# A change to a kernel

A Trainium2 kernel in raw Bass. Each change is traced through the code before it is run; then its result is given, and at the end why.

## The inputs

From the reference program:

~~~python
kernel_name = 'mk_xattn_ffn_d1_seqx_r4_4917d7'
~~~

The reference program's inputs, by name, type and shape:

~~~text
x: float32 [16, 256, 256]
ctx_768: float32 [16, 256, 192]
L0_xattn_w_q: float32 [256, 1024]
L0_xattn_w_k: float32 [192, 1024]
L0_xattn_w_v: float32 [192, 1024]
L0_xattn_w_o: float32 [1024, 256]
L0_xattn_b_o: float32 [256]
L0_ffn_router_w: float32 [256, 8]
L0_ffn_router_b: float32 [8]
L0_ffn_w1: float32 [8, 256, 1024]
L0_ffn_b1: float32 [8, 1024]
L0_ffn_w2: float32 [8, 1024, 256]
L0_ffn_b2: float32 [8, 256]
~~~

## The kernel

This version passes the check below. Parts that the changes do not touch are left out, as marked.

~~~python
from contextlib import ExitStack
import concourse.bass as bass
from concourse import mybir
F32 = mybir.dt.float32
F32R = mybir.dt.float32r
BF16 = mybir.dt.bfloat16
I32 = mybir.dt.int32
ALU = mybir.AluOpType
ACT = mybir.ActivationFunctionType
AX = mybir.AxisListType
P = 128
B, S, D = 16, 256, 256
CD = 192
HD = 64
INNER = 1024
PAIRS = INNER // P
ST = S // P
DC = D // P
NE, HID = 8, 1024
HC = HID // P
N = B * S
CAP = -(-N * 5 // (NE * 4))
ET = CAP // P
EPS = 1e-5
SCALE = HD ** -0.5
BIG = 65536.0
ID, GATE = D, D + 1
ROW = D + 1 + NE
HALF = CAP // 2
PERIODS = B * PAIRS // 2
PER_B = PAIRS // 2
UNITS = 4
XRING = 4
TURNS = -(-ET // 2)
TURN_AFTER = (3, 5, 7)
WSPLITS = 4
SPLITS = [(0, 0), (1, 0), (2, 0), (0, 1), (1, 1), (2, 1), (3, 0), (3, 1)]
assert CAP == ET * P and CAP % 2 == 0 and HALF <= 512
def timeline():
    out = [("ln1_stats", 0), ("ctx", 0), ("split", 0), ("ln1", 0), ("split", 1), ("xt", 0), ("q", 0), ("k", 0),
           ("split", 2), ("split", 3)]
    for m in range(PERIODS + 2):
        b, r = divmod(m, PER_B)
        live, turned, more = m < PERIODS, 1 <= m < PERIODS + 1, m + 1 < PERIODS
        if live:
            out += [("scores", m), ("max", m), ("exp0", m), ("exp1", m), ("norm0", m)]
        if m >= 2:
            out += [("pv", m - 2)]
        if live:
            out += [("exp2", m), ("norm1", m)]
        if more:
            out += [("q", m + 1)]
        if turned:
            out += [("turn0", m - 1)]
        if live:
            out += [("exp3", m), ("norm2", m), ("norm3", m)]
        if more:
            out += [("k", m + 1)]
        if turned:
            out += [("turn1", m - 1)]
        out += {0: [("split", 4)], 1: [("split", 5)], 2: [("split", 6)], 3: [("split", 7)]}.get(m, [])
        if b + 1 < B:
            out += {0: [("ln1_stats", b + 1), ("ctx", b + 1)], 1: [("ln1", b + 1)]}.get(r, [])
        if b >= 2:
            out += {1: [("ln2", b - 2)], 2: [("x2t", b - 2)], 3: [("gate", b - 2), ("rank", b - 2)]}.get(r, [])
        if live:
            out += [("v", m)]
        if turned:
            out += [("turn2", m - 1)]
        if r == 1 and b + 1 < B:
            out += [("xt", b + 1)]
        if r == 2 and b >= 1:
            out += [("o", ST * (b - 1))]
        if r == 0 and 2 <= b < B:
            out += [("o", ST * (b - 2) + 1), ("ln2_stats", b - 2)]
        if r == 3 and b == B - 1:
            out += [("o", ST * (b - 1) + 1), ("ln2_stats", b - 1)]
        if b >= 2:
            out += {2: [("logits", b - 2)], 3: [("pos", b - 2), ("slot", b - 2)]}.get(r, [])
        if turned:
            out += [("turn3", m - 1)]
        if b >= 2 and r == 3:
            out += [("pick", b - 2)]
        if m == PERIODS:
            out += [("ln2", B - 2), ("x2t", B - 2), ("logits", B - 2), ("gate", B - 2), ("rank", B - 2)]
        if m == PERIODS + 1:
            out += [("pos", B - 2), ("slot", B - 2), ("pick", B - 2)]
    out = [step for at, step in enumerate(out) if step not in out[:at]]
    out += [("o", ST * B - 2), ("o", ST * B - 1)]
    out += [(stage, B - 1) for stage in ("ln2_stats", "ln2", "x2t", "logits", "gate", "rank", "pos", "slot", "pick")]
    return out
def w_piece(w, cut):
    n = w.shape[1] // (WSPLITS // 2)
    return w[:, cut * n:(cut + 1) * n, :]
TIMELINE = timeline()
WORK_BANKS = 3
WORKS = [(s, n) for s, n in TIMELINE if s in ("xt", "q", "k", "v", "pv", "o", "x2t", "logits", "pos")]
WORK_READ = {"xt": "xt_lo", "q": "q_lo", "k": "k_lo", "v": "v_sb", "pv": "a_lo", "o": "x2", "x2t": "x2t_sb",
             "logits": "biased", "pos": "slots"}
def build(nc, x, ctxt, wq, wk, wv, wo, bo, rw, rb, w1, b1, w2, b2, out):
    es = ExitStack()
    with es:
        sems = {}
        def sem(name):
            if name not in sems:
                sems[name] = es.enter_context(nc.semaphore("s_" + name))
            return sems[name]
        def sb(stack, name, shape, dt=F32):
            return stack.enter_context(nc.sbuf_tensor(name, [P, *shape], dt))
        psum = es.enter_context(nc.psum_tensor("psum", [P, 8, 512], F32))
        table = nc.dram_tensor("slot_table", [NE * CAP, ROW], F32, kind="Internal").ap()
        ident = sb(es, "ident", [P])
        b1t = sb(es, "b1t", [NE, HC])
        first = ExitStack()
        wqh, wql = (sb(first, n, [DC, INNER], F32R) for n in ("wqh", "wql"))
        wkh, wkl = (sb(first, n, [2, INNER], F32R) for n in ("wkh", "wkl"))
        wvh, wvl = (sb(first, n, [2, INNER], F32R) for n in ("wvh", "wvl"))
        rest = ExitStack()
        woh, wol = (sb(rest, n, [PAIRS, D], F32R) for n in ("woh", "wol"))
        xin = sb(rest, "xin", [XRING, ST, D])
        xn = sb(rest, "xn", [ST, D])
        xth, xtl = (sb(rest, n, [2, DC, S], F32R) for n in ("xth", "xtl"))
        c0 = sb(rest, "c0", [2, S])
        c1 = sb(rest, "c1", [2, S])
# ... lines 125 to 129 left out
        v = sb(rest, "v", [2, ST, INNER])
        prob = sb(rest, "prob", [2, UNITS, ST, S])
        probt = sb(rest, "probt", [2, UNITS, ST, S])
        early = ExitStack()
        sb(early, "before_wo", [PAIRS, S])
# ... lines 135 to 140 left out
        row = sb(rest, "row", [2, ST, ROW])
        x2t = sb(rest, "x2t", [DC, S])
        bo_all = sb(rest, "bo_all", [D])
        rwt = sb(rest, "rwt", [DC, NE])
# ... lines 145 to 152 left out
        dumpi = sb(rest, "dumpi", [ET], I32)
        negmax = sb(rest, "negmax", [2, UNITS, ST])
        total = sb(rest, "total", [2, UNITS, ST])
        invtot = sb(rest, "invtot", [2, UNITS, ST])
        stats = sb(rest, "stats", [ST, 6])
        mean_var = {n: sb(rest, n + "_mean_var", [ST, 2]) for n in ("ln1", "ln2")}
        rstd = {n: sb(rest, n + "_rstd", [ST]) for n in ("ln1", "ln2")}
        shifted, newton, power = (sb(rest, n, [ST]) for n in ("shifted", "newton", "power"))
        logit, lexp, gates = (sb(rest, n, [ST, NE]) for n in ("logit", "lexp", "gates"))
        lmax, lsum, linv = (sb(rest, n, [ST]) for n in ("lmax", "lsum", "linv"))
        above, equal = (sb(rest, n, [ST, NE, NE]) for n in ("above", "equal"))
        rank, slot, valid, lowkey, highkey = (sb(rest, n, [ST, NE])
                                              for n in ("rank", "slot", "valid", "lowkey", "highkey"))
        chosen = sb(rest, "chosen", [ST, NE], BF16)
        before = sb(rest, "before", [NE], BF16)
        pick, same = (sb(rest, n, [2, ST]) for n in ("pick", "same"))
        picki = sb(rest, "picki", [2, 2, ST], I32)
        rest.close()
# ... lines 171 to 185 left out
        b2_all = sb(late, "b2_all", [NE, D])
        flat = lambda t: t.rearrange("p a b s -> p (a b s)")
        raw = [v[:, 0, 0, :], v[:, 0, 1, :], flat(prob[:, 1, 0:2, :, :]), flat(probt[:, 1, 0:2, :, :]),
               v[:, 1, 0, :], v[:, 1, 1, :]]
        def pieces(at):
            which, half = SPLITS[at]
            if which == 3:
                part = slice(half * PAIRS // 2, (half + 1) * PAIRS // 2)
                return wo_raw[:, half, :, :], woh[:, part, :], wol[:, part, :]
            cols = slice(half * 512, (half + 1) * 512)
            return (raw[at].rearrange("p (k n) -> p k n", k=2), (wqh, wkh, wvh)[which][:, :, cols],
                    (wql, wkl, wvl)[which][:, :, cols])
        out_rows = out
        block = es.enter_context(nc.Block())
        def all_stored(eng):
            eng.wait_ge(sem("spare_clear"), 16)
            for r in range(2):
                eng.wait_ge(sem(f"x2_out{r}"), 16 * B // 2)
        @block.sync
        def _(sp):
            def load_x(b):
                if b >= XRING:
                    sp.wait_ge(sem("x2"), ST * (b - XRING + 1))
                sp.dma_start(xin[:, b % XRING, :, :], x[b].rearrange("(t p) d -> p t d", p=P))\
                  .then_inc(sem(f"x_in{b % XRING}"), 16)
            def load_ctx(b):
                if b >= 2:
                    sp.wait_ge(sem("ctx"), b - 1)
                cols = slice(b * S, (b + 1) * S)
                sp.dma_start(c0[:, b % 2, :], ctxt[0:P, cols]).then_inc(sem(f"ctx_in{b % 2}"), 16)
                for h in range(2):
                    sp.dma_start(c1[h * HD:(h + 1) * HD, b % 2, :], ctxt[P:CD, cols])\
                      .then_inc(sem(f"ctx_in{b % 2}"), 16)
            def load_piece(at):
                which, half = SPLITS[at]
                w, cols = (wq, wk, wv, wo)[which], slice(half * 512, (half + 1) * 512)
                dst = pieces(at)[0]
                if which == 0:
                    sp.dma_start(dst, w[:, cols].rearrange("(k p) n -> p k n", p=P)).then_inc(sem(f"w_in{at}"), 16)
                elif which == 3:
                    sp.dma_start(dst, w[cols, :].rearrange("(k p) n -> p k n", p=P)).then_inc(sem(f"w_in{at}"), 16)
                else:
                    sp.dma_start(dst[:, 0, :], w[0:P, cols]).then_inc(sem(f"w_in{at}"), 16)
                    for h in range(2):
                        sp.dma_start(dst[h * HD:(h + 1) * HD, 1, :], w[P:CD, cols]).then_inc(sem(f"w_in{at}"), 16)
# ... lines 231 to 263 left out
            def load_w(e):
                if e >= 1:
                    sp.wait_ge(sem("wsplit_hi"), WSPLITS * e)
                    sp.wait_ge(sem("wsplit_lo"), WSPLITS * e)
                sp.dma_start(w1r[:, :, :], w1[e].rearrange("(k p) n -> p k n", p=P)).then_inc(sem("w1_in"), 16)
                sp.dma_start(w2r[:, :, :], w2[e].rearrange("(k p) n -> p k n", p=P)).then_inc(sem("w2_in"), 16)
            def load_rows(e):
                if e >= 2:
                    sp.wait_ge(sem("y"), ET * (e - 1))
                sp.dma_start(rows[:, e % 2, :, :],
                             table[e * CAP:(e + 1) * CAP, :].rearrange("(s p) w -> p s w", p=P))\
                  .then_inc(sem(f"rows_in{e % 2}"), 16)
            load_w(0)
            sp.wait_ge(sem("scatter"), 16 * 2 * ST * B)
            all_stored(sp)
            load_rows(0)
# ... lines 280 to 287 left out
        def _(pool):
            done = [0]
            def link(ins):
                done[0] += 1
                ins.then_inc(sem("pool"), 1)
                pool.wait_ge(sem("pool"), done[0])
            def link_as(name, ins):
                ins.then_inc(sem(name), 1)
                told[name] = told.get(name, 0) + 1
                pool.wait_ge(sem(name), told[name])
            told = {}
# ... lines 299 to 302 left out
            def ctx(b):
                p = b % 2
                pool.wait_ge(sem(f"ctx_in{p}"), 48 * (b // 2 + 1))
                if b >= 2:
                    pool.wait_ge(sem("k"), 4 * (b - 1))
                    pool.wait_ge(sem("v"), 4 * (b - 1))
                link(pool.tensor_copy(c1s[0:HD, p, :], c1[0:HD, p, :]))
                link(pool.tensor_copy(c1t[HD:P, :], c1[HD:P, p, :]))
                link(pool.tensor_copy(c0h[:, p, :], c0[:, p, :]))
                link(pool.tensor_tensor(c1s[HD:P, p, :], c1[HD:P, p, :], c1t[HD:P, :].bitcast(F32), ALU.subtract))
                link_as("ctx", pool.tensor_tensor(c0l[:, p, :], c0[:, p, :], c0h[:, p, :].bitcast(F32),
                                                  ALU.subtract))
            def inverse_root(which, n):
                pool.wait_ge(sem(f"{which}_var"), n + 1)
                if n >= 1:
                    pool.wait_ge(sem(which), n)
                root = rstd[which][:, :]
                link(pool.tensor_scalar(shifted[:, :], mean_var[which][:, :, 1], EPS, None, ALU.add))
                link(pool.tensor_tensor(root, shifted[:, :], power[:, :], ALU.pow))
                link(pool.tensor_tensor(newton[:, :], root, root, ALU.mult))
                link(pool.tensor_tensor(newton[:, :], newton[:, :], shifted[:, :], ALU.mult))
                link(pool.tensor_scalar(newton[:, :], newton[:, :], -0.5, 1.5, ALU.mult, ALU.add))
                link_as(f"{which}_rstd", pool.tensor_tensor(root, root, newton[:, :], ALU.mult))
            def ln1(b):
                pool.wait_ge(sem("const_in"), 48)
                pool.wait_ge(sem("ln1"), b + 1)
                for t in range(ST):
                    link_as("residual", pool.tensor_tensor(xin[:, b % XRING, t, :], xin[:, b % XRING, t, :],
                                                           bo_all[:, :], ALU.add))
            def constants():
                link(pool.memset(upto[:, :], 1.0))
                link(pool.affine_select(out=upto[:, :], in_=upto[:, :], compare_op=ALU.is_ge, fill=0.0, base=0,
                                        pattern=[[1, P]], channel_multiplier=-1))
                link(pool.memset(ones[:, :], 1.0))
                link(pool.memset(before[:, :], 0.0))
                link(pool.memset(lower[:, :, :], 1.0))
                link(pool.affine_select(out=lower[:, :, :], in_=lower[:, :, :], compare_op=ALU.is_gt, fill=0.0,
                                        base=0, pattern=[[1, NE], [-1, NE]], channel_multiplier=0))
                link(pool.iota(slot0i[:, :], pattern=[[CAP, NE]], base=-1, channel_multiplier=0))
                link(pool.iota(dumpi[:, :], pattern=[[P, ET]], base=N, channel_multiplier=1))
                link(pool.iota(toki[:, :], pattern=[[P, ST]], base=0, channel_multiplier=1))
                link(pool.tensor_copy(slot0[:, :], slot0i[:, :]))
                link(pool.tensor_copy(tok[:, :], toki[:, :]))
                link(pool.memset(blank[:, :, :], 0.0))
                link_as("blank", pool.tensor_copy(blank[:, :, ID], dumpi[:, :]))
            def slots(b):
                if b == 0:
                    pool.wait_ge(sem("table_clear"), 16 * NE)
                pool.wait_ge(sem("picks"), b + 1)
                for k in range(2):
                    for t in range(ST):
                        pool.indirect_dma_start(
                            out=table, out_offset=bass.IndirectOffsetOnAxis(ap=picki[:, b % 2, k, t:t + 1], axis=0),
                            in_=row[:, b % 2, t, :], in_offset=None, bounds_check=NE * CAP - 1,
                            oob_is_err=False).then_inc(sem("scatter"), 16)
                pool.wait_ge(sem("scatter"), 16 * 2 * ST * (b + 1))
            did = set()
            for stage, n in TIMELINE:
                if stage == "ctx":
                    ctx(n)
                if stage in ("ln1_stats", "ln2_stats"):
                    inverse_root(stage[:3], n)
                if stage == "ln1":
                    if n == 1 and "c" not in did:
                        did.add("c")
                        constants()
                    ln1(n)
                if stage == "pick":
                    slots(n)
            all_stored(pool)
            for e in range(NE):
                pool.wait_ge(sem("rowi"), e + 1)
                if e >= 1:
                    pool.wait_ge(sem("added"), 16 * ET * e)
                for s in range(ET):
                    pool.wait_ge(sem("y"), ET * e + s + 1)
                    pool.indirect_dma_start(
                        out=out_rows, out_offset=bass.IndirectOffsetOnAxis(ap=rowi[:, e % 2, s:s + 1], axis=0),
                        in_=y[:, e % 2, s, :], in_offset=None, bounds_check=N + CAP - 1, oob_is_err=True,
                        compute_op=ALU.add).then_inc(sem("added"), 16)
        @block.tensor
        def _(pe):
            work = {w: n for n, w in enumerate(WORKS)}
            def bank(stage, n):
                at = work[stage, n]
                if at >= WORK_BANKS:
                    s, m = WORKS[at - WORK_BANKS]
                    pe.wait_ge(sem(WORK_READ[s]), m + 1)
                return psum[:, 5 + at % WORK_BANKS, :]
            def products(dst, terms):
                for j, (lhs, rhs) in enumerate(terms):
                    mm = pe.matmul(dst, lhs, rhs, start=(j == 0), stop=(j == len(terms) - 1))
                return mm
            def xt(b):
                dst = bank("xt", b)
                pe.wait_ge(sem("ln1"), b + 1)
                for k in range(DC):
                    for t in range(ST):
                        mm = pe.transpose(dst[:, k * S + t * P:k * S + (t + 1) * P],
                                          xn[:, t, k * P:(k + 1) * P], ident[:, :])
                mm.then_inc(sem("xt"), 1)
            def q(n):
                b, dst = n // 4, bank("q", n)
                pe.wait_ge(sem("xt_lo"), b + 1)
                if n in (0, 2):
                    pe.wait_ge(sem("split_lo"), 1 if n == 0 else 4)
                for cc in range(2):
                    cols = slice((n % 4 * 2 + cc) * P, (n % 4 * 2 + cc + 1) * P)
                    mm = products(dst[:, cc * S:(cc + 1) * S],
                                  [(w[:, k, cols], a[:, b % 2, k, :]) for k in range(DC)
                                   for w, a in ((wqh, xth), (wqh, xtl), (wql, xth))])
                mm.then_inc(sem("q"), 1)
            def k(n):
                b, dst = n // 4, bank("k", n)
                pe.wait_ge(sem("ctx"), b + 1)
                if n in (0, 2):
                    pe.wait_ge(sem("split_lo"), 2 if n == 0 else 5)
                for cc in range(2):
                    cols = slice((n % 4 * 2 + cc) * P, (n % 4 * 2 + cc + 1) * P)
                    mm = products(dst[:, cc * S:(cc + 1) * S],
                                  [(wkh[:, 0, cols], c0h[:, b % 2, :]), (wkh[:, 0, cols], c0l[:, b % 2, :]),
                                   (wkl[:, 0, cols], c0h[:, b % 2, :]), (wkh[:, 1, cols], c1s[:, b % 2, :]),
                                   (wkl[:, 1, cols], c1s[:, b % 2, :])])
                mm.then_inc(sem("k"), 1)
            def v_(n):
                b, half, t = n // 4, n % 4 // 2, n % 2
                dst = bank("v", n)
                pe.wait_ge(sem("ctx"), b + 1)
                if n in (0, 2):
                    pe.wait_ge(sem("split_lo"), 3 if n == 0 else 6)
                cols, tt = slice(half * 512, half * 512 + 512), slice(t * P, (t + 1) * P)
                products(dst, [(c0h[:, b % 2, tt], wvh[:, 0, cols]), (c0l[:, b % 2, tt], wvh[:, 0, cols]),
                               (c0h[:, b % 2, tt], wvl[:, 0, cols]), (c1s[:, b % 2, tt], wvh[:, 1, cols]),
                               (c1s[:, b % 2, tt], wvl[:, 1, cols])]).then_inc(sem("v"), 1)
            def scores(m):
                pe.wait_ge(sem("q_lo"), m + 1)
                pe.wait_ge(sem("k_lo"), m + 1)
                terms = ((qh, kh), (qh, kl), (ql, kh))
                for cc in range(2):
                    if m >= 1:
                        pe.wait_ge(sem("exp"), UNITS * (m - 1) + 2 * (cc + 1))
                    for qb in range(ST):
                        cols = slice(qb * P, (qb + 1) * P)
                        for j, (a, w) in enumerate(terms):
                            for h in range(2):
                                r = slice(h * HD, (h + 1) * HD)
                                mm = pe.matmul(psum[:, 2 * cc + h, qb * S:(qb + 1) * S], a[r, m % 2, cc, cols],
                                               w[r, m % 2, cc, :], start=(j == 0), stop=(j == len(terms) - 1))
                                if qb == ST - 1 and j == len(terms) - 1:
                                    mm.then_inc(sem("scores"), 1)
            def turn(m, u):
                at = UNITS * m + u
                if at >= 1:
                    pe.wait_ge(sem("probt"), at)
                pe.wait_ge(sem("norm"), at + 1)
                for qb in range(ST):
                    for kb in range(ST):
                        mm = pe.transpose(psum[:, 4, kb * S + qb * P:kb * S + (qb + 1) * P],
                                          prob[:, m % 2, u, qb, kb * P:(kb + 1) * P], ident[:, :])
                mm.then_inc(sem("turn"), 1)
            def pv(m):
                b, c = divmod(2 * m, PAIRS)
                dst = bank("pv", m)
                pe.wait_ge(sem("v_sb"), 4 * b + (2 if c < PAIRS // 2 else 4))
                pe.wait_ge(sem("probt"), UNITS * (m + 1))
                for cc in range(2):
                    for kb in range(ST):
                        for h in range(2):
                            cols = slice((2 * (c + cc) + h) * HD, (2 * (c + cc) + h + 1) * HD)
                            mm = pe.matmul(dst[h * HD:(h + 1) * HD, cc * S:(cc + 1) * S], v[:, b % 2, kb, cols],
                                           probt[:, m % 2, 2 * cc + h, kb, :], start=(kb == 0), stop=(kb == ST - 1))
                mm.then_inc(sem("pv"), 1)
            def o(n):
                b, t = divmod(n, ST)
                dst, tt = bank("o", n), slice(t * P, (t + 1) * P)
                pe.wait_ge(sem("a_lo"), PER_B * (b + 1))
                if n == 0:
                    pe.wait_ge(sem("split_lo"), 8)
                products(dst[:, 0:D], [(a[:, b % 2, c, tt], w[:, c, :]) for c in range(PAIRS)
                                       for a, w in ((ah, woh), (ah, wol), (al, woh))]).then_inc(sem("o"), 1)
            def x2t_(b):
                dst = bank("x2t", b)
                pe.wait_ge(sem("ln2"), b + 1)
                for k in range(DC):
                    for t in range(ST):
                        mm = pe.transpose(dst[:, k * S + t * P:k * S + (t + 1) * P],
                                          row[:, b % 2, t, k * P:(k + 1) * P], ident[:, :])
                mm.then_inc(sem("x2t"), 1)
            def logits(b):
                dst = bank("logits", b)
                pe.wait_ge(sem("x2t_sb"), b + 1)
                for t in range(ST):
                    mm = products(dst[:, t * NE:(t + 1) * NE],
                                  [(x2t[:, k, t * P:(t + 1) * P], rwt[:, k, :]) for k in range(DC)])
                mm.then_inc(sem("logits"), 1)
            def pos(b):
                dst = bank("pos", b)
                pe.wait_ge(sem("chosen"), b + 1)
                products(dst[:, 0:NE], [(upto[:, :], chosen[:, 0, :]), (ones[:, :], before[:, :])])
                products(dst[:, NE:2 * NE], [(upto[:, :], chosen[:, 1, :]), (ones[:, :], chosen[:, 0, :]),
                                             (ones[:, :], before[:, :])]).then_inc(sem("pos"), 1)
            pe.wait_ge(sem("ident"), 1)
            steps = dict(xt=xt, q=q, k=k, v=v_, scores=scores, pv=pv, o=o, x2t=x2t_, logits=logits, pos=pos,
                         turn0=lambda m: turn(m, 0), turn1=lambda m: turn(m, 1), turn2=lambda m: turn(m, 2),
                         turn3=lambda m: turn(m, 3))
            for stage, n in TIMELINE:
                if stage in steps:
                    steps[stage](n)
            def turn_rows(e, u):
                pe.wait_ge(sem(f"rows_in{e % 2}"), 16 * (e // 2 + 1))
                at = TURNS * e + u
                if at >= 2:
                    pe.wait_ge(sem("buf_lo"), at - 1)
                for s in range(2 * u, min(2 * u + 2, ET)):
                    for kk in range(DC):
                        col = (s - 2 * u) * D + kk * P
                        mm = pe.transpose(psum[:, 6 + at % 2, col:col + P],
                                          rows[:, e % 2, s, kk * P:(kk + 1) * P], ident[:, :])
                mm.then_inc(sem("turn_rows"), 1)
# ... lines 522 to 561 left out
        def _(act):
            copy = lambda dst, src, **kw: act.activation(dst, src, ACT.Copy, **kw)
            def work_bank(stage, n):
                return psum[:, 5 + WORKS.index((stage, n)) % WORK_BANKS, :]
            def split(w):
                act.wait_ge(sem(f"w_in{w}"), 48 if SPLITS[w][0] in (1, 2) else 16)
                whole, head, _ = pieces(w)
                copy(head, whole).then_inc(sem("split_hi"), 1)
            def xt(b):
                act.wait_ge(sem("xt"), b + 1)
                if b >= 2:
                    act.wait_ge(sem("q"), 4 * (b - 1))
                copy(xth[:, b % 2, :, :], work_bank("xt", b).rearrange("p (k s) -> p k s", k=DC))\
                    .then_inc(sem("xt_hi"), 1)
            def q(n):
                act.wait_ge(sem("q"), n + 1)
                if n >= 2:
                    act.wait_ge(sem("scores"), 4 * (n - 1))
                copy(qh[:, n % 2, :, :], work_bank("q", n).rearrange("p (c s) -> p c s", c=2), scale=SCALE)\
                    .then_inc(sem("q_hi"), 1)
            def k(n):
                act.wait_ge(sem("k"), n + 1)
                if n >= 2:
                    act.wait_ge(sem("scores"), 4 * (n - 1))
                copy(kh[:, n % 2, :, :], work_bank("k", n).rearrange("p (c s) -> p c s", c=2))\
                    .then_inc(sem("k_hi"), 1)
            def v_(n):
                b, half, t = n // 4, n % 4 // 2, n % 2
                act.wait_ge(sem("v"), n + 1)
                if n in (0, 1, 4):
                    act.wait_ge(sem("split_lo"), {0: 1, 1: 2, 4: 6}[n])
                if b >= 2:
                    act.wait_ge(sem("pv"), PER_B * (b - 1))
                copy(v[:, b % 2, t, half * 512:half * 512 + 512], work_bank("v", n)).then_inc(sem("v_sb"), 1)
            def exps(m, u):
                act.wait_ge(sem("max"), UNITS * m + u + 1)
                if m == 1 and u == 0:
                    act.wait_ge(sem("split_lo"), 3)
                if m >= 2:
                    act.wait_ge(sem("turn"), UNITS * (m - 2) + u + 1)
                for qb in range(ST):
                    last = act.activation(prob[:, m % 2, u, qb, :], psum[:, u, qb * S:(qb + 1) * S], ACT.Exp,
                                          bias=negmax[:, m % 2, u, qb:qb + 1],
                                          accum_out=total[:, m % 2, u, qb:qb + 1])
                last.then_inc(sem("exp"), 1)
            def turn(m, u):
                act.wait_ge(sem("turn"), UNITS * m + u + 1)
                if m == 1 and u == 0:
                    act.wait_ge(sem("split_lo"), 4)
                if m >= 2:
                    act.wait_ge(sem("pv"), m - 1)
                copy(probt[:, m % 2, u, :, :], psum[:, 4, :].rearrange("p (k s) -> p k s", k=ST))\
                    .then_inc(sem("probt"), 1)
            def pv(m):
                b, c = divmod(2 * m, PAIRS)
                act.wait_ge(sem("pv"), m + 1)
                if m == PER_B:
                    act.wait_ge(sem("split_lo"), 8)
                if b >= 2:
                    act.wait_ge(sem("o"), ST * (b - 1))
                copy(ah[:, b % 2, c:c + 2, :], work_bank("pv", m).rearrange("p (c s) -> p c s", c=2))\
                    .then_inc(sem("a_hi"), 1)
            def x2t_(b):
                act.wait_ge(sem("x2t"), b + 1)
                if b >= 1:
                    act.wait_ge(sem("logits"), b)
                copy(x2t[:, :, :], work_bank("x2t", b).rearrange("p (k s) -> p k s", k=DC))\
                    .then_inc(sem("x2t_sb"), 1)
            def gate(b):
                act.wait_ge(sem("shifted"), b + 1)
                act.activation(lexp[:, :, :], logit[:, :, :], ACT.Exp).then_inc(sem("gate_exp"), 1)
            steps = dict(split=split, xt=xt, q=q, k=k, v=v_, pv=pv, x2t=x2t_, gate=gate,
                         exp0=lambda m: exps(m, 0), exp1=lambda m: exps(m, 1), exp2=lambda m: exps(m, 2),
                         exp3=lambda m: exps(m, 3), turn0=lambda m: turn(m, 0), turn1=lambda m: turn(m, 1),
                         turn2=lambda m: turn(m, 2), turn3=lambda m: turn(m, 3))
            for stage, n in TIMELINE:
                if stage in steps:
                    steps[stage](n)
            def split_w(e, piece):
                r, part, cut = e % 2, *divmod(piece, WSPLITS // 2)
                act.wait_ge(sem(("w1_in", "w2_in")[part]), 16 * (e + 1))
                if e >= 2:
                    act.wait_ge(sem("down"), ET * (e - 1))
                if e == 1 and piece == 0:
                    act.wait_ge(sem("slots"), B)
                    act.wait_ge(sem("scatter"), 16 * 2 * ST * B)
                    all_stored(act)
                copy(w_piece((w1h, w2h)[part][r], cut), w_piece((w1r, w2r)[part], cut))\
                    .then_inc(sem("wsplit_hi"), 1)
            def turn_rows(e, u):
                at, s0, s1 = TURNS * e + u, 2 * u, min(2 * u + 2, ET)
                act.wait_ge(sem("turn_rows"), at + 1)
                if e >= 2:
                    act.wait_ge(sem("up"), HC * (e - 1))
                src = psum[:, 6 + at % 2, :].rearrange("p (s k c) -> p k s c", k=DC, c=P)
                for kk in range(DC):
                    last = copy(bufh[:, e % 2, kk, s0 * P:s1 * P].rearrange("p (s c) -> p s c", c=P),
                                src[:, kk, 0:s1 - s0, :])
                last.then_inc(sem("buf_hi"), 1)
            act.wait_ge(sem("b1_in"), 16)
            act.wait_ge(sem("q"), PERIODS)
# ... lines 663 to 668 left out
            for e in range(NE):
                for j in range(HC):
# ... lines 671 to 674 left out
                    act.activation(hid[:, at % 2, :].rearrange("p (a s) -> p a s", a=2),
                                   psum[:, 2 * (at % 2):2 * (at % 2) + 2, 0:HALF], ACT.Gelu,
                                   bias=b1t[:, e, j:j + 1]).then_inc(sem("gelu"), 1)
                    if e + 1 < NE and j in TURN_AFTER:
                        turn_rows(e + 1, TURN_AFTER.index(j))
                if e + 1 < NE:
# ... lines 681 to 683 left out
        def _(dve):
            done = [0]
            def link(ins):
                done[0] += 1
                ins.then_inc(sem("dve"), 1)
                dve.wait_ge(sem("dve"), done[0])
            def work_bank(stage, n):
                return psum[:, 5 + WORKS.index((stage, n)) % WORK_BANKS, :]
            def rest_of(dst, whole, head):
                return dve.tensor_tensor(dst, whole, head.bitcast(F32), ALU.subtract)
            def ln_stats(which, n, src):
                if n >= 1:
                    dve.wait_ge(sem(f"{which}_rstd"), n)
                for t in range(ST):
                    last = dve.bn_stats(stats[:, t, :], src(t))
                link(last)
                for t in range(ST):
                    last = dve.bn_aggr(mean_var[which][:, t, :], stats[:, t, :])
                last.then_inc(sem(f"{which}_var"), 1)
            def ln_apply(which, n, src, dst):
                dve.wait_ge(sem(f"{which}_rstd"), n + 1)
                for t in range(ST):
                    last = dve.tensor_scalar(dst(t), src(t), mean_var[which][:, t, 0:1], rstd[which][:, t:t + 1],
                                             ALU.subtract, ALU.mult)
                last.then_inc(sem(which), 1)
            def split(w):
                dve.wait_ge(sem("split_hi"), w + 1)
                whole, head, rest_ = pieces(w)
                rest_of(rest_, whole, head).then_inc(sem("split_lo"), 1)
            def ln1_stats(b):
                dve.wait_ge(sem(f"x_in{b % XRING}"), 16 * (b // XRING + 1))
                ln_stats("ln1", b, lambda t: xin[:, b % XRING, t, :])
            def ln1(b):
                if b >= 1:
                    dve.wait_ge(sem("xt"), b)
                ln_apply("ln1", b, lambda t: xin[:, b % XRING, t, :], lambda t: xn[:, t, :])
            def xt(b):
                dve.wait_ge(sem("xt_hi"), b + 1)
                rest_of(xtl[:, b % 2, :, :], work_bank("xt", b).rearrange("p (k s) -> p k s", k=DC),
                        xth[:, b % 2, :, :]).then_inc(sem("xt_lo"), 1)
            def q(n):
                dve.wait_ge(sem("q_hi"), n + 1)
                dve.scalar_tensor_tensor(ql[:, n % 2, :, :], work_bank("q", n).rearrange("p (c s) -> p c s", c=2),
                                         SCALE, qh[:, n % 2, :, :].bitcast(F32), ALU.mult, ALU.subtract)\
                   .then_inc(sem("q_lo"), 1)
            def k(n):
                dve.wait_ge(sem("k_hi"), n + 1)
                rest_of(kl[:, n % 2, :, :], work_bank("k", n).rearrange("p (c s) -> p c s", c=2),
                        kh[:, n % 2, :, :]).then_inc(sem("k_lo"), 1)
            def maxima(m):
                for u in range(UNITS):
                    dve.wait_ge(sem("scores"), UNITS * m + u + 1)
                    dve.tensor_reduce(negmax[:, m % 2, u, :], psum[:, u, :].rearrange("p (q s) -> p q s", q=ST),
                                      AX.X, ALU.max, negate=True).then_inc(sem("max"), 1)
            def norm(m, u):
                dve.wait_ge(sem("exp"), UNITS * m + u + 1)
                link(dve.reciprocal(invtot[:, m % 2, u, :], total[:, m % 2, u, :]))
                for qb in range(ST):
                    last = dve.tensor_scalar(prob[:, m % 2, u, qb, :], prob[:, m % 2, u, qb, :],
                                             invtot[:, m % 2, u, qb:qb + 1], None, ALU.mult)
                last.then_inc(sem("norm"), 1)
            def pv(m):
                b, c = divmod(2 * m, PAIRS)
                dve.wait_ge(sem("a_hi"), m + 1)
                if m == PER_B:
                    dve.wait_ge(sem("table_clear"), 16 * NE)
                    dve.wait_ge(sem("spare_clear"), 16)
                rest_of(al[:, b % 2, c:c + 2, :], work_bank("pv", m).rearrange("p (c s) -> p c s", c=2),
                        ah[:, b % 2, c:c + 2, :]).then_inc(sem("a_lo"), 1)
            def o(n):
                b, t = divmod(n, ST)
                dve.wait_ge(sem("o"), n + 1)
                if t == 0:
                    dve.wait_ge(sem("residual"), ST * (b + 1))
                    if b >= 2:
                        dve.wait_ge(sem(f"x2_out{b % 2}"), 16 * (b // 2))
                dve.tensor_tensor(x2[:, b % 2, t, :], work_bank("o", n)[:, 0:D], xin[:, b % XRING, t, :], ALU.add)\
                   .then_inc(sem("x2"), 1)
            def ln2_stats(b):
                dve.wait_ge(sem("x2"), ST * (b + 1))
                ln_stats("ln2", b, lambda t: x2[:, b % 2, t, :])
            def ln2(b):
                if b >= 2:
                    dve.wait_ge(sem("scatter"), 16 * 2 * ST * (b - 1))
                ln_apply("ln2", b, lambda t: x2[:, b % 2, t, :], lambda t: row[:, b % 2, t, 0:D])
            def logits(b):
                dve.wait_ge(sem("logits"), b + 1)
                if b == 0:
                    dve.wait_ge(sem("const_in"), 48)
                dve.tensor_tensor(logit[:, :, :], work_bank("logits", b)[:, 0:ST * NE]
                                  .rearrange("p (t e) -> p t e", t=ST),
                                  rb_all[:, :].unsqueeze(1).to_broadcast([P, ST, NE]), ALU.add)\
                   .then_inc(sem("biased"), 1)
                dve.wait_ge(sem("biased"), b + 1)
                link(dve.tensor_reduce(lmax[:, :], logit[:, :, :], AX.X, ALU.max))
                dve.tensor_tensor(logit[:, :, :], logit[:, :, :], lmax[:, :].unsqueeze(2).to_broadcast([P, ST, NE]),
                                  ALU.subtract).then_inc(sem("shifted"), 1)
            def gate(b):
                dve.wait_ge(sem("gate_exp"), b + 1)
                link(dve.tensor_reduce(lsum[:, :], lexp[:, :, :], AX.X, ALU.add))
                link(dve.reciprocal(linv[:, :], lsum[:, :]))
                link(dve.tensor_tensor(gates[:, :, :], lexp[:, :, :],
                                       linv[:, :].unsqueeze(2).to_broadcast([P, ST, NE]), ALU.mult))
                shape = [P, ST, NE, NE]
                other = gates[:, :, :].unsqueeze(2).to_broadcast(shape)
                own = gates[:, :, :].unsqueeze(3).to_broadcast(shape)
                for t in range(ST):
                    dve.tensor_tensor(above[:, t], other[:, t], own[:, t], ALU.is_gt)
                    last = dve.tensor_tensor(equal[:, t], other[:, t], own[:, t], ALU.is_equal)
                last.then_inc(sem("compared"), 1)
            def rank_(b):
                shape = [P, ST, NE, NE]
                dve.wait_ge(sem("compared"), b + 1)
                link(dve.tensor_tensor(equal[:, :, :, :], equal[:, :, :, :],
                                       lower[:, :, :].unsqueeze(1).to_broadcast(shape), ALU.mult))
                link(dve.tensor_tensor(above[:, :, :, :], above[:, :, :, :], equal[:, :, :, :], ALU.add))
                link(dve.tensor_reduce(rank[:, :, :], above[:, :, :, :], AX.X, ALU.add))
                dve.tensor_scalar(chosen[:, :, :], rank[:, :, :], 2.0, None, ALU.is_lt).then_inc(sem("chosen"), 1)
            def slot_(b):
                dve.wait_ge(sem("pos"), b + 1)
                count = work_bank("pos", b)[:, 0:ST * NE].rearrange("p (t e) -> p t e", t=ST)
                dve.tensor_tensor(slot[:, :, :], count, slot0[:, :].unsqueeze(1).to_broadcast([P, ST, NE]), ALU.add)
                dve.scalar_tensor_tensor(valid[:, :, :], count, float(CAP), chosen[:, :, :], ALU.is_le, ALU.mult)\
                   .then_inc(sem("slots"), 1)
                dve.wait_ge(sem("slots"), b + 1)
                for t in range(ST):
                    link(dve.tensor_tensor(before[:, :], before[:, :], chosen[:, t, :], ALU.add))
                dve.tensor_tensor(row[:, b % 2, :, GATE:ROW], gates[:, :, :], valid[:, :, :], ALU.mult)
                dve.tensor_scalar(row[:, b % 2, :, ID], tok[:, :], float(b * S), None, ALU.add)
                dve.scalar_tensor_tensor(lowkey[:, :, :], slot[:, :, :], -BIG, valid[:, :, :], ALU.add, ALU.mult)
                dve.scalar_tensor_tensor(highkey[:, :, :], slot[:, :, :], 1.0, valid[:, :, :], ALU.add, ALU.mult)\
                   .then_inc(sem("keys"), 1)
            def pick_(b):
                dve.wait_ge(sem("keys"), b + 1)
                if b >= 2:
                    dve.wait_ge(sem("scatter"), 16 * 2 * ST * (b - 1))
                dve.tensor_reduce(pick[:, 0, :], lowkey[:, :, :], AX.X, ALU.min)
                link(dve.tensor_reduce(pick[:, 1, :], highkey[:, :, :], AX.X, ALU.max))
                dve.tensor_scalar(pick[:, 0, :], pick[:, 0, :], BIG, None, ALU.add)
                link(dve.tensor_scalar(pick[:, 1, :], pick[:, 1, :], -1.0, None, ALU.add))
                link(dve.tensor_tensor(same[:, 0, :], pick[:, 1, :], pick[:, 0, :], ALU.is_le))
                link(dve.scalar_tensor_tensor(pick[:, 1, :], same[:, 0, :], BIG, pick[:, 1, :], ALU.mult, ALU.add))
                dve.tensor_copy(picki[:, b % 2, :, :], pick[:, :, :]).then_inc(sem("picks"), 1)
            steps = dict(split=split, ln1=ln1, xt=xt, q=q, k=k, max=maxima, pv=pv, o=o,
                         norm0=lambda m: norm(m, 0), norm1=lambda m: norm(m, 1), norm2=lambda m: norm(m, 2),
                         norm3=lambda m: norm(m, 3),
                         ln1_stats=ln1_stats, ln2_stats=ln2_stats, ln2=ln2, logits=logits, gate=gate, rank=rank_, slot=slot_, pick=pick_)
            for stage, n in TIMELINE:
                if stage in steps:
                    steps[stage](n)
            def split_w(e, piece):
                r, part, cut = e % 2, *divmod(piece, WSPLITS // 2)
                dve.wait_ge(sem("wsplit_hi"), WSPLITS * e + piece + 1)
                rest_of(w_piece((w1l, w2l)[part][r], cut), w_piece((w1r, w2r)[part], cut),
                        w_piece((w1h, w2h)[part][r], cut)).then_inc(sem("wsplit_lo"), 1)
            def turn_rows(e, u):
                at, s0, s1 = TURNS * e + u, 2 * u, min(2 * u + 2, ET)
                dve.wait_ge(sem("buf_hi"), at + 1)
                src = psum[:, 6 + at % 2, :].rearrange("p (s k c) -> p k s c", k=DC, c=P)
                for kk in range(DC):
                    part = lambda a: a[:, e % 2, kk, s0 * P:s1 * P].rearrange("p (s c) -> p s c", c=P)
                    last = rest_of(part(bufl), src[:, kk, 0:s1 - s0, :], part(bufh))
                last.then_inc(sem("buf_lo"), 1)
            def row_numbers(e):
                dve.wait_ge(sem(f"rows_in{e % 2}"), 16 * (e // 2 + 1))
                if e >= 2:
                    dve.wait_ge(sem("added"), 16 * ET * (e - 1))
                dve.tensor_copy(rowi[:, e % 2, :], rows[:, e % 2, :, ID]).then_inc(sem("rowi"), 1)
            def split_hid(at):
                j = at % HC
                dve.wait_ge(sem("gelu"), at + 1)
                if j == 0 and at:
                    dve.wait_ge(sem("down"), ET * (at // HC))
                dve.tensor_copy(hidh[:, j, :], hid[:, at % 2, :]).then_inc(sem("hid_hi"), 1)
                dve.wait_ge(sem("hid_hi"), at + 1)
                rest_of(hidl[:, j, :], hid[:, at % 2, :], hidh[:, j, :]).then_inc(sem("hid_lo"), 1)
            def weigh(e, s):
                dve.wait_ge(sem("down"), ET * e + s + 1)
                if e >= 2 and s == 0:
                    dve.wait_ge(sem("added"), 16 * ET * (e - 1))
                link(dve.tensor_tensor(y[:, e % 2, s, :], psum[:, 4 + (ET * e + s) % 2, 0:D], b2_all[:, e, :], ALU.add))
                dve.tensor_scalar(y[:, e % 2, s, :], y[:, e % 2, s, :], rows[:, e % 2, s, GATE + e:GATE + e + 1],
                                  None, ALU.mult).then_inc(sem("y"), 1)
            for piece in range(WSPLITS):
                split_w(0, piece)
            for u in range(TURNS):
                turn_rows(0, u)
            for e in range(NE):
                for j in range(HC):
                    split_hid(HC * e + j)
                    if e + 1 < NE and j in TURN_AFTER:
                        turn_rows(e + 1, TURN_AFTER.index(j))
                row_numbers(e)
                if e == 0:
                    dve.wait_ge(sem("b2_in"), 16)
                for s in range(ET):
                    if e + 1 < NE and s < WSPLITS:
                        split_w(e + 1, s)
                    weigh(e, s)
def kernel(x, ctx_768, L0_xattn_w_q, L0_xattn_w_k, L0_xattn_w_v, L0_xattn_w_o, L0_xattn_b_o,
# ... lines 884 to 897 left out
    for name, a in ins.items():
        a = np.ascontiguousarray(a)
        arrays[f"in_{name}"] = a
        args.append(nc.dram_tensor(f"in_{name}", a.shape, F32, kind="ExternalInput").ap())
    args.append(nc.dram_tensor("out_rows", (N + CAP, D), F32, kind="ExternalOutput").ap())
# ... lines 903 to 906 left out
~~~

## The check

Each version is built for the chip and then run in the instruction-level simulator with its race detector on. The run must end, and the outputs must be finite and agree with the reference within bounds. A version can fail by a data race, a semaphore race, a deadlock, NaN or inf, wrong values, a read of memory that it has not written, or a refusal by the build. The simulator fills memory that was never written with NaN and refuses most reads of bytes that still belong to an earlier tile.

## Change 1, to the kernel above

~~~diff
--- before.py
+++ after.py
@@ -43,51 +43,54 @@
         b, r = divmod(m, PER_B)
         live, turned, more = m < PERIODS, 1 <= m < PERIODS + 1, m + 1 < PERIODS
         if live:
-            out += [("scores", m), ("max", m), ("exp0", m), ("exp1", m), ("norm0", m)]
+            out += [("scores", m), ("max", m), ("exp0", m), ("exp1", m), ("inv0", m), ("norm0", m), ("norm1", m)]
         if m >= 2:
             out += [("pv", m - 2)]
         if live:
-            out += [("exp2", m), ("norm1", m)]
+            out += [("exp2", m)]
         if more:
             out += [("q", m + 1)]
         if turned:
             out += [("turn0", m - 1)]
         if live:
-            out += [("exp3", m), ("norm2", m), ("norm3", m)]
+            out += [("exp3", m), ("inv1", m), ("norm2", m), ("norm3", m)]
+        if r == 0 and 3 <= b < B:
+            out += [("pos", b - 3), ("slot", b - 3)]
         if more:
             out += [("k", m + 1)]
         if turned:
             out += [("turn1", m - 1)]
         out += {0: [("split", 4)], 1: [("split", 5)], 2: [("split", 6)], 3: [("split", 7)]}.get(m, [])
+        if r == 0 and 3 <= b < B:
+            out += [("pick", b - 3)]
         if b + 1 < B:
             out += {0: [("ln1_stats", b + 1), ("ctx", b + 1)], 1: [("ln1", b + 1)]}.get(r, [])
-        if b >= 2:
+        if 2 <= b < B:
             out += {1: [("ln2", b - 2)], 2: [("x2t", b - 2)], 3: [("gate", b - 2), ("rank", b - 2)]}.get(r, [])
+        if r == 2 and b + 1 < B:
+            out += [("xt", b + 1)]
         if live:
             out += [("v", m)]
         if turned:
             out += [("turn2", m - 1)]
-        if r == 1 and b + 1 < B:
-            out += [("xt", b + 1)]
-        if r == 2 and b >= 1:
+        if r == 2 and 1 <= b < B:
             out += [("o", ST * (b - 1))]
         if r == 0 and 2 <= b < B:
             out += [("o", ST * (b - 2) + 1), ("ln2_stats", b - 2)]
         if r == 3 and b == B - 1:
             out += [("o", ST * (b - 1) + 1), ("ln2_stats", b - 1)]
-        if b >= 2:
-            out += {2: [("logits", b - 2)], 3: [("pos", b - 2), ("slot", b - 2)]}.get(r, [])
+        if r == 2 and 2 <= b < B:
+            out += [("logits", b - 2)]
         if turned:
             out += [("turn3", m - 1)]
-        if b >= 2 and r == 3:
-            out += [("pick", b - 2)]
         if m == PERIODS:
-            out += [("ln2", B - 2), ("x2t", B - 2), ("logits", B - 2), ("gate", B - 2), ("rank", B - 2)]
+            out += [("pos", B - 3), ("slot", B - 3), ("pick", B - 3), ("ln2", B - 2), ("x2t", B - 2),
+                    ("logits", B - 2), ("gate", B - 2), ("rank", B - 2)]
         if m == PERIODS + 1:
             out += [("pos", B - 2), ("slot", B - 2), ("pick", B - 2)]
-    out = [step for at, step in enumerate(out) if step not in out[:at]]
     out += [("o", ST * B - 2), ("o", ST * B - 1)]
     out += [(stage, B - 1) for stage in ("ln2_stats", "ln2", "x2t", "logits", "gate", "rank", "pos", "slot", "pick")]
+    assert len(set(out)) == len(out)
     return out
 def w_piece(w, cut):
     n = w.shape[1] // (WSPLITS // 2)
@@ -355,7 +358,12 @@
                             out=table, out_offset=bass.IndirectOffsetOnAxis(ap=picki[:, b % 2, k, t:t + 1], axis=0),
                             in_=row[:, b % 2, t, :], in_offset=None, bounds_check=NE * CAP - 1,
                             oob_is_err=False).then_inc(sem("scatter"), 16)
-                pool.wait_ge(sem("scatter"), 16 * 2 * ST * (b + 1))
+            def norm(m, u):
+                pool.wait_ge(sem("inv"), 2 * m + u // 2 + 1)
+                for qb in range(ST):
+                    last = pool.tensor_scalar(prob[:, m % 2, u, qb, :], prob[:, m % 2, u, qb, :],
+                                              invtot[:, m % 2, u, qb:qb + 1], None, ALU.mult)
+                last.then_inc(sem("norm"), 1)
             did = set()
             for stage, n in TIMELINE:
                 if stage == "ctx":
@@ -369,6 +377,8 @@
                     ln1(n)
                 if stage == "pick":
                     slots(n)
+                if stage in ("norm0", "norm1", "norm2", "norm3"):
+                    norm(n, int(stage[4:]))
             all_stored(pool)
             for e in range(NE):
                 pool.wait_ge(sem("rowi"), e + 1)
@@ -735,13 +745,12 @@
                     dve.wait_ge(sem("scores"), UNITS * m + u + 1)
                     dve.tensor_reduce(negmax[:, m % 2, u, :], psum[:, u, :].rearrange("p (q s) -> p q s", q=ST),
                                       AX.X, ALU.max, negate=True).then_inc(sem("max"), 1)
-            def norm(m, u):
-                dve.wait_ge(sem("exp"), UNITS * m + u + 1)
-                link(dve.reciprocal(invtot[:, m % 2, u, :], total[:, m % 2, u, :]))
-                for qb in range(ST):
-                    last = dve.tensor_scalar(prob[:, m % 2, u, qb, :], prob[:, m % 2, u, qb, :],
-                                             invtot[:, m % 2, u, qb:qb + 1], None, ALU.mult)
-                last.then_inc(sem("norm"), 1)
+            def inverse(m, half):
+                dve.wait_ge(sem("exp"), UNITS * m + 2 * (half + 1))
+                if m >= 2:
+                    dve.wait_ge(sem("norm"), UNITS * (m - 2) + 2 * (half + 1))
+                dve.reciprocal(invtot[:, m % 2, 2 * half:2 * half + 2, :], total[:, m % 2, 2 * half:2 * half + 2, :])\
+                   .then_inc(sem("inv"), 1)
             def pv(m):
                 b, c = divmod(2 * m, PAIRS)
                 dve.wait_ge(sem("a_hi"), m + 1)
@@ -825,8 +834,7 @@
                 link(dve.scalar_tensor_tensor(pick[:, 1, :], same[:, 0, :], BIG, pick[:, 1, :], ALU.mult, ALU.add))
                 dve.tensor_copy(picki[:, b % 2, :, :], pick[:, :, :]).then_inc(sem("picks"), 1)
             steps = dict(split=split, ln1=ln1, xt=xt, q=q, k=k, max=maxima, pv=pv, o=o,
-                         norm0=lambda m: norm(m, 0), norm1=lambda m: norm(m, 1), norm2=lambda m: norm(m, 2),
-                         norm3=lambda m: norm(m, 3),
+                         inv0=lambda m: inverse(m, 0), inv1=lambda m: inverse(m, 1),
                          ln1_stats=ln1_stats, ln2_stats=ln2_stats, ln2=ln2, logits=logits, gate=gate, rank=rank_, slot=slot_, pick=pick_)
             for stage, n in TIMELINE:
                 if stage in steps:
~~~

### Trace

1. The hunks in diff order.
 - `timeline()`: `inv0`/`inv1` are added and `norm1` moves before `pv`. `pos`/`slot`/`pick` move to the next block's r=0. `xt` moves from r=1 to r=2, the bounds become `b < B`, an m == PERIODS list gains B-3, and an assert replaces the duplicate filter.
 - Pool `slots`: the closing wait on `scatter` goes.
 - Pool `norm(m, u)`: new, touching `prob`, `invtot`, `inv` and `norm`.
 - Pool dispatch: calls `norm` for norm0 to norm3.
 - DVE: `norm` becomes `inverse(m, half)`, touching `total`, `invtot`, `inv`, `exp` and `norm`.
 - DVE `steps`: inv0 and inv1 replace the norms.

2. Are steps lost or doubled? `pos(b-3)` at r=0 covers 0..12 for b=3..15. m=64 adds 13, m=65 adds 14, and the tail adds 15. `ln2`, `x2t`, `gate` and `logits` cover 0..13 in the loop, then 14 at m=64 and 15 in the tail. `o` even entries cover 0..28 and the tail adds 30. `o` odd entries cover 1..27 at r=0, 29 at m=63, and 31 in the tail. `xt(b+1)` at r=2 gives 1..15. No step repeats, so the assert holds.

3. Can shared timeline order now deadlock? `q(4)` is issued at m=3 and needs `xt_lo` 2, and `xt(1)` is at m=2. `inv0` needs `exp` 4m+2, after exp0 and exp1. `inv1` needs 4m+4, after exp3. `turn0(m-1)` needs `norm` 4(m-1)+1, from the previous period. `inverse(m)` needs norms of m-2. `slot` directly follows `pos`, so the work bank's `slots` reader is near. `ln2_stats(2)` in block 4 needs `ln2` at 2, and `ln2(1)` is in block 3. Every wait listed here points backwards in `TIMELINE`, so no cycle forms among them.

4. Does Pool's norm see finished data? DVE waits `exp`, and its `reciprocal` increments `inv`. Pool waits `2 * m + u // 2 + 1`: m=0,u=0 waits 1, m=0,u=3 waits 2, m=63,u=3 waits 128. inv0(0) is increment 1 and inv1(63) is increment 128. The counts match. `prob`, `invtot` and `total` are SBUF tensors, legal for Pool, and each core handles its own partitions. The last instruction's `norm` increment releases the PE. Both qb instructions run in order on each core, so the earlier half is done too.

5. Are `invtot`, `total` and `prob` reused too early? At m=2, half=0, DVE waits `norm` 2, which is norm0(0) and norm1(0). Half=1 waits 4. At m=63 half=1 it waits 4*61+4=248. Pool is the only incrementer. ACT `exps(2,0)` waits `turn` 1, which follows norm(0,0), which follows `inv`, so `total` and `prob` are free. The raw alias in `prob[:, 1, 0:2]` is guarded by `split_lo` 3 in `exps(1,0)`, and Pool norm(1,0) comes after that exponential. This closes on `if m >= 2:` and the `turn` wait.

6. Does delaying `pos`/`slot` break single-buffered router tensors? `rank(0)` is at block 2 r=3, `slot(0)` at block 3 r=0, `gate(1)` at block 3 r=3. `gates`, `chosen` and `valid` are consumed first. PE `pos(0)` reads `chosen`, and DVE `slot_` waits `pos`. At the end, m=64 places pos/slot/pick(13) before gate/rank(14), and m=65 places slot(14) before the tail's gate(15). `before` is updated through `link`, ahead of the next `chosen` increment. No overwrite appears.

7. Do DVE neighbours lose a needed wait with the removed `link`? `reciprocal` now feeds only Pool. The following statistics, rank and pick chains keep their own `link` or named waits. That removal is harmless.

8. What does the removed Pool wait leave? Each `slots(b)` issues 4 scatters adding 64 to `scatter`, all reading `row[:, b % 2, t, :]` and `picki[:, b % 2, ...]`. The remaining consumers are `ln2(b)` and `pick_(b)`, each waiting `16 * 2 * ST * (b - 1)` for b>=2, and the final waits for 1024.

 First trip: pick(0) at block 3 r=0 lets Pool issue slots(0). pick(1) at block 4 r=0 has no `scatter` wait, because b=1. It raises `picks` to 2, so Pool issues slots(1). DVE then reaches ln2(2) at block 4 r=1 and waits `scatter` >= 64, meaning slots(0).

9. Does anything order slots(0)'s completion before slots(1)'s issue? Pool between them runs norms, `ctx`, roots and residuals, and none waits on `scatter`. PE and ACT have no `scatter` wait in this part. DVE's first such wait is ln2(2) itself. So up to 128 increments may be outstanding, and 64 can be reached from a mix of both groups.

 The Trainium skill's DMA page says that two in-flight DMAs sharing a semaphore can satisfy the earlier one's wait with the later one's engine increments, and that same-queue DMAs are not ordered in completion. `ln2(2)` would then write `row[:, 0, t, 0:D]` while a scatter of slots(0) still reads it.

10. Is a middle trip better? Before slots(8) issues, pick(8) waits 64*7=448, meaning slots 0..6. slots(7) may still be open. ln2(9) waits 512 to cover slots(7), yet slots(8) can supply counts. pick(8)'s own 448 can likewise be met by slots(7) in place of slots(6). At the last trip, ln2(15) waits 896 for slots(13) after pick(14) has released slots(14). The old closing wait kept a single group in flight, so each threshold had only one meaning. The final 1024 is a full total and stays sound.

11. How large is the exposure in time? About four periods lie between slots(0) and slots(1), so simulated values probably come out right. A detector based on ordering does not use that gap. The passing code keeps separate semaphores for buffers in flight together (`x_in{b % XRING}`, `ctx_in{b % 2}`, `x2_out{r}`). `added` is waited in full before the next expert's group. How the detector treats several indirect DMAs of one queue is not shown. If it counts them as completing in order, this closes.

12. Weighing: the Pool normalization, reuse waits and timeline all close. The open fault is the `scatter` threshold at ln2(2), which increments of slots(0) or slots(1) can meet. The forecast is a semaphore race, with the overwrite of `row` as its data-side consequence. The remaining doubt is a detector that accepts one queue as ordered.

Verdict before the run: it fails with a semaphore race (chance of passing: 35 in 100).

### Result

The version failed with a data race.

~~~text
RaceCondition: Serialization hazard (Pool instruction with Q7 core 4 reading SBUF partitions 64-79 then Pool instruction with Q7 core 0 reading SBUF partitions 64-79): the earlier instruction completes at semaphore $128 >= 64 and engine Pool has only waited for $128 >= 0 when the current instruction issues; two Q7 cores both reading, or both writing, the same 16 SBUF partitions at the same time can corrupt data and hang the Pool engine (seen on trn2 hardware). Make the Pool engine wait for the earlier instruction's completion before it issues the current one.
Earlier instruction:
I-602 :  PL DMACopy out=[dt.float32@slot_table_set:[[265, 5120], [1, 265]]] in=[dt.float32@row_set+265:[[1060, 128], [1, 265]], dt.int32@picki_set+3:[[8, 128], [1, 1]], R[Pool_val_5119_600]] queue=qPoolDynamic mode=Copy oob_is_err=False cce_op=AluOpType.bypass single_packet=False ant_dge_precooked=False  update:S[s_scatter]+=16
Current instruction:
I-622 :  PL TensorCopy wait:S[s_pool]>=61 out=[dt.float32r@c1t_set+16384:[[256, 64], [1, 256]]] in=[dt.float32@c1_set+32768:[[512, 64], [1, 256]]]  update:S[s_pool]++1
~~~

## Trying a fix

I-602 is the last scatter of slots(0): `picki_set+3` is k=1, t=1, and it completes at `scatter` 64. In block 3, `pick` 0 is followed by `ctx` 4. I-622 is that `ctx`'s copy from `c1[HD:P, p, :]`, at element 32768, partition 64. Counted from there, Q7 core 0 reads partitions 64-79, which core 4 reads for I-602. Pool has waited for `scatter` 0 only, because the change deleted the closing wait in `slots`. `ctx` n needs `16 * 2 * ST * (n - 3)` before its upper-half copy; its later subtract is then covered. This keeps the deletion and waits only where cores change. Steps 8 to 10's overlapping groups stay open after the last `ctx`: `ln2` 14 runs after `pick` 13. Each `slots(b)` must therefore first wait for its predecessors' `16 * 2 * ST * b`.

~~~diff
--- before.py
+++ after.py
@@ -311,4 +311,6 @@
                     pool.wait_ge(sem("v"), 4 * (b - 1))
                 link(pool.tensor_copy(c1s[0:HD, p, :], c1[0:HD, p, :]))
+                if b >= 4:
+                    pool.wait_ge(sem("scatter"), 16 * 2 * ST * (b - 3))
                 link(pool.tensor_copy(c1t[HD:P, :], c1[HD:P, p, :]))
                 link(pool.tensor_copy(c0h[:, p, :], c0[:, p, :]))
@@ -353,4 +355,6 @@
                     pool.wait_ge(sem("table_clear"), 16 * NE)
                 pool.wait_ge(sem("picks"), b + 1)
+                if b >= 1:
+                    pool.wait_ge(sem("scatter"), 16 * 2 * ST * b)
                 for k in range(2):
                     for t in range(ST):
~~~

`ctx` 4 to 15 now wait for 64 to 768, exactly the scatters already issued, so neither wait can deadlock on a later step. The wait in `slots` orders each group's increments after all earlier ones, which makes the `ln2` and `pick_` thresholds unambiguous. Other printed Pool compute operands start at partition 0. What remains is a fault hidden behind the first, in the moved router steps or the unlinked norms; earlier `ctx` calls after norms raised no complaint. Chance of passing: 83 in 100.

The patched version passed the check.

The run confirms that both waits together clear the report and that nothing else fails; it tests neither hunk alone, and the patched version was not run on a chip. The patch cures the fault. "Each `slots(b)` must" and "only where cores change" are too strong: `ctx(b + 3)` already waits for `16 * 2 * ST * b` when b is 1 to 12, so the new wait adds order only from b=13, and it stands where no core changes: it is there for the shared thresholds. It gives up the overlap of the scatters with `ctx`'s upper-half copy and later Pool work.

## Why change 1 failed

The deciding rule comes from the message, together with the counting of Q7 cores from the operand's start partition: a wait or an explicit drain must show Pool an instruction's completion before another core reads the same 16 partitions that the instruction reads, or writes the same 16 that it writes. `link` could not supply that, because it waits on `pool`. The same copy stands in the original passing kernel, protected by the closing wait in `slots`.

The hazard class is real on trn2, but harm for this pair is unclear. The linked `inverse_root` instructions lie between, and the Trainium skill's GPSIMD and tensor engine pages call each Q7 strict FIFO and complete an instruction only when all eight cores are done, so the scatter's core may already have left it. No run shows this.

The trace in hindsight. Step 9 reached the place, "Pool between them runs norms, `ctx`, roots and residuals, and none waits on `scatter`", but asked only about the next scatter group. It never compared the open scatters with the partition ranges of the instructions after them. Step 4 assumed that "each core handles its own partitions", which fits the new norms but not operands starting at `HD`. The slices of `ctx`, together with `("ctx", b + 1)` two entries after `("pick", b - 3)`, showed the pair before the run.

Step 8 listed only DVE consumers and the final waits, leaving out Pool's own later instructions. Step 11's doubt about several DMAs on one queue missed that one DMA and one copy suffice. Step 12 and the verdict therefore named only the `scatter` threshold and forecast a semaphore race, where the run reported a data race inside Pool.

The shared-threshold fault of steps 8 to 10 also follows from the deleted wait. The run stopped in `ctx(4)`, before `slots(1)`, so no run shows it. The patched version does not have it: each group's increments are ordered after the increments that an earlier threshold counts.

To carry over. When a wait for a Pool instruction's completion is removed, here a scatter's, compare its operands with those of each later Pool instruction up to the next wait for that completion. Cores are counted from each operand's start partition, so two operands that share partitions but start at different ones can put two cores on the same 16 partitions, both reading or both writing.
